# A change to a kernel

A Trainium2 kernel in raw Bass. Each change is traced through the code before it is run; then its result is given, and at the end why.

## The inputs

From the reference program:

~~~python
kernel_name = 'mk_xattn_ffn_d1_seqx_r4_7cec41'
~~~

The reference program's inputs, by name, type and shape:

~~~text
x: float32 [32, 256, 256]
ctx_1024: float32 [32, 77, 256]
mask_BxS2_bk0: bool [32, 77]
L0_xattn_ln_x_g: float32 [256]
L0_xattn_ln_x_b: float32 [256]
L0_xattn_ln_l_g: float32 [256]
L0_xattn_ln_l_b: float32 [256]
L0_xattn_q_gamma: float32 [64]
L0_xattn_k_gamma: float32 [64]
L0_xattn_W_q: float32 [256, 256]
L0_xattn_W_kv: float32 [256, 512]
L0_xattn_W_out: float32 [256, 256]
L0_xattn_b_out: float32 [256]
L0_ffn_gate_weight: float32 [8, 256]
L0_ffn_gate_bias: float32 [8]
L0_ffn_up_weights: float32 [8, 128, 256]
L0_ffn_down_weights: float32 [8, 256, 128]
L0_ffn_shared_up_weight: float32 [512, 256]
L0_ffn_shared_down_weight: float32 [256, 512]
~~~

## The kernel

This version passes the check below. Parts that the changes do not touch are left out, as marked.

~~~python
from contextlib import ExitStack
import concourse.bass as bass
from concourse import mybir
F32 = mybir.dt.float32
F32R = mybir.dt.float32r
U8 = mybir.dt.uint8
ALU = mybir.AluOpType
ACT = mybir.ActivationFunctionType
AX_X = mybir.AxisListType.X
LN_EPS = 1e-5
RMS_EPS = 1e-8
MASKED = 3.0e38
ROUTED_SCALE = 2.5
DMA = 16
def build(nc, x, ctx_in, mask, g_x, b_x, g_l, b_l, q_gamma, k_gamma, w_q, w_kv, w_out, b_out,
          gate_t, gate_bias, up_t, down_t, out):
    B, S, D = x.shape
    C = ctx_in.shape[1]
    P = 128
    DH = q_gamma.shape[0]
    H = D // DH
    T = S // P
    FT = D // P
    KEYS = S + C
    CH = 3
    KC = KEYS // CH
    KPAD = KEYS + KEYS % 2
    E = gate_t.shape[1]
    F = up_t.shape[1] // P
    FS = F - E
    PAIRS = F // 2
    SP_PAIRS = FS // 2
    U = T * H
    G = E // 4
    assert KC * CH == KEYS and KC <= P and D == 256 and S == 256 and 2 * DH == P and FS == 4
    ACC = 1 + 2 * E
    with ExitStack() as stack:
        def sb(name, shape, dt=F32):
            return stack.enter_context(nc.sbuf_tensor(name, shape, dt))
        def sem(name):
            return stack.enter_context(nc.semaphore(name))
        ident = sb("ident", [P, P])
# ... lines 43 to 49 left out
        gam_qk = sb("gam_qk", [P, 1])
# ... lines 51 to 80 left out
        k_scale = sb("k_scale", [KC, CH * H])
        k_rms = sb("k_rms", [KC, CH, D])
        v_sb = sb("v_sb", [KC, CH, D])
        k_hi, k_lo = sb("k_hi", [P, FT, KPAD], F32R), sb("k_lo", [P, FT, KPAD], F32R)
# ... lines 85 to 90 left out
        PT_RING = 3
# ... lines 92 to 127 left out
        HID_RING = 3
# ... lines 129 to 132 left out
        attn_ps = stack.enter_context(nc.psum_tensor("attn_ps", [P, 4, 512], F32))
        up_ps = stack.enter_context(nc.psum_tensor("up_ps", [P, 2, 512], F32))
        down_ps = stack.enter_context(nc.psum_tensor("down_ps", [P, 2, 512], F32))
# ... lines 136 to 148 left out
        k_sq_done, v_done, k_hi_done = sem("k_sq_done"), sem("v_done"), sem("k_hi_done")
# ... lines 150 to 154 left out
        k_sum_done, k_norm_done, k_rms_done, k_lo_done = sem("k_sum_done"), sem("k_norm_done"), sem("k_rms_done"), sem("k_lo_done")
        masked_done, neg_max_done = sem("masked_done"), sem("neg_max_done")
        row_inv_done, attn_done, at_lo_done, x1_done = sem("row_inv_done"), sem("attn_done"), sem("at_lo_done"), sem("x1_done")
        ln2_step, var2_done, x2_hat_done, x2_lo_done = sem("ln2_step"), sem("var2_done"), sem("x2_hat_done"), sem("x2_lo_done")
        logits_done, router_step = sem("logits_done"), sem("router_step")
        hid_hi_done, acc_done = sem("hid_hi_done"), sem("acc_done")
        rstd1_done, ln_lo_done, x_res_done = sem("rstd1_done"), sem("ln_lo_done"), sem("x_res_done")
        q_scale_done, k_scale_done, rstd2_done, hid_lo_done = sem("q_scale_done"), sem("k_scale_done"), sem("rstd2_done"), sem("hid_lo_done")
        PARTS = (slice(1, 3), slice(0, 1))
        K_ORDER = (1, 0, 2)
        LN1_STEPS = 2 * (T + 1)
        LN2_STEPS = 2 * T
        ROUTER_STEPS = 23
        block = stack.enter_context(nc.Block())
        def steps(eng, step):
            step(0, False, True)
            step(1, True, True)
            with eng.Fori(2, B - 1) as b:
                step(b, True, True)
            step(B - 1, True, False)
        @block.sync
        def _(sp):
            def load(b, first):
                if not first:
                    sp.wait_ge(x_hat_done, b)
                    sp.wait_ge(x_res_done, b)
                    sp.wait_ge(mask_done, b)
                sp.dma_start(x_in[:], x[b].rearrange("(t p) d -> p t d", p=P)).then_inc(x_loaded, DMA)
                sp.dma_start(c_in[:], ctx_in[b]).then_inc(c_loaded, DMA)
                sp.dma_start(mask_in[:], mask[b].partition_broadcast(P)).then_inc(mask_loaded, DMA)
            def store(b):
                sp.wait_ge(acc_done, b * ACC + ACC)
                sp.dma_start(out[b].rearrange("(t p) d -> p t d", p=P), acc[:]).then_inc(stored, DMA)
# ... lines 188 to 195 left out
            def step(b, experts, following):
                if following and not (isinstance(b, int) and b == 0):
                    load(b + 1, False)
                if experts:
                    store(b - 1)
# ... lines 201 to 204 left out
        def _(pe):
            def split_product(out_ap, stationary, moving, first, last):
                (s_hi, s_lo), (m_hi, m_lo) = stationary, moving
                nc.tensor.matmul(out_ap, s_hi, m_hi, start=first, stop=False)
                nc.tensor.matmul(out_ap, s_hi, m_lo, start=False, stop=False)
                return nc.tensor.matmul(out_ap, s_lo, m_hi, start=False, stop=last)
            def transpose_ln(b, experts):
                pe.wait_ge(x_hat_done, b + 1)
                if not (isinstance(b, int) and b == 0) and not experts:
                    pe.wait_ge(q_lo_done, b)
                    pe.wait_ge(q_norm_done, b)
                for ft in range(FT):
                    if experts:
                        pe.wait_ge(relu_done, (b - 2) * PAIRS + PAIRS - 1 + ft)
                    for t in range(T):
                        nc.tensor.transpose(up_ps[:, ft, t * P:(t + 1) * P], x_hat[:, t, ft * P:(ft + 1) * P], ident[:])
                    nc.tensor.transpose(up_ps[:, ft, S:KEYS], c_hat[:, ft * P:(ft + 1) * P],
                                        ident[0:C, 0:C]).then_inc(lnt_ps, 1)
            def project_q(b):
                for ft in range(FT):
                    for k in range(FT):
                        cols = slice(ft * P, (ft + 1) * P)
                        last = split_product(up_ps[:, 0, ft * S:(ft + 1) * S],
                                             (w_hi[:, k, cols], w_lo[:, k, cols]),
                                             (ln_hi[:, k, 0:S], ln_lo[:, k, 0:S]), k == 0, k == FT - 1)
                last.then_inc(q_ps, 1)
            def project_kv(b, c):
                if c == 1:
                    pe.wait_ge(ln_hi_done, (b + 1) * FT)
                    pe.wait_ge(ln_lo_done, (b + 1) * FT)
                if not (isinstance(b, int) and b == 0):
                    pe.wait_ge(pt_done, b * U - {1: 2, 2: 1, 0: 0}[c])
                rows = slice(c * KC, (c + 1) * KC)
                for k in range(FT):
                    last = split_product(attn_ps[0:KC, c, :], (ln_hi[:, k, rows], ln_lo[:, k, rows]),
                                         (w_hi[:, k, D:3 * D], w_lo[:, k, D:3 * D]), k == 0, k == FT - 1)
                last.then_inc(kv_ps, 1)
            def sum_q_squares(b, first):
                pe.wait_ge(q_sq_done, b + 1)
                if first:
                    pe.wait_ge(head_sel_done, 1)
                for t in range(T):
                    for ft in range(FT):
                        last = nc.tensor.matmul(up_ps[:, 1, t * H + 2 * ft:t * H + 2 * ft + 2],
                                                q_sq[:, ft, t * P:(t + 1) * P], head_sel[:], start=True, stop=True)
                last.then_inc(qn_ps, 1)
            def transpose_k(b):
                pe.wait_ge(v_done, b + 1)
                for i, c in enumerate(K_ORDER):
                    pe.wait_ge(k_rms_done, b * CH + max(i + 1, 2))
                    for ft in range(FT):
                        last = nc.tensor.transpose(attn_ps[:, ft, c * KC:(c + 1) * KC],
                                                   k_rms[:, c, ft * P:(ft + 1) * P], ident[0:KC, 0:KC])
                        if i == CH - 1:
                            last.then_inc(kt_ps, 1)
            def scores(b, u):
                t, h = divmod(u, H)
                if u < 2:
                    pe.wait_ge(k_hi_done, b * FT + u + 1)
                    pe.wait_ge(k_lo_done, b * FT + u + 1)
                elif u >= 3:
                    pe.wait_ge(masked_done, b * U + u - 2)
                ft, rows = h // 2, slice((h % 2) * DH, (h % 2 + 1) * DH)
                cols = slice(t * P, (t + 1) * P)
                split_product(attn_ps[:, u % 3, 0:KPAD], (q_hi[rows, ft, cols], q_lo[rows, ft, cols]),
                              (k_hi[rows, ft, :], k_lo[rows, ft, :]), True, True).then_inc(score_ps, 1)
            def transpose_probs(b, u):
                pe.wait_ge(prob_done, b * U + u + 1)
                if u < 3:
                    pe.wait_ge(masked_done, b * U + 6 + u)
                else:
                    pe.wait_ge(pt_done, b * U + u - 2)
                for c in range(CH):
                    last = nc.tensor.transpose(attn_ps[0:KC, (u + 2) % 3, c * P:(c + 1) * P],
                                               probs[:, u, c * KC:(c + 1) * KC], ident[:])
                last.then_inc(pt_ps, 1)
            def probs_times_v(b, u, first):
                if u == 0:
                    if not first:
                        pe.wait_ge(x2_lo_done, b)
                        pe.wait_ge(logits_done, b)
                pe.wait_ge(pt_done, b * U + u + 1)
                h = u % H
                for c in range(CH):
                    last = nc.tensor.matmul(attn_ps[:, 3, u * DH:(u + 1) * DH],
                                            probs_t[:, u % PT_RING, c * P:(c + 1) * P],
                                            v_sb[:, c, h * DH:(h + 1) * DH], start=(c == 0), stop=(c == CH - 1))
                last.then_inc(pv_ps, 1)
            def transpose_attn(b, following):
                pe.wait_ge(attn_done, b + 1)
                if following:
                    pe.wait_ge(ln_full_done, (b + 2) * FT)
                else:
                    pe.wait_ge(relu_done, b * PAIRS)
                for t in range(T):
                    for ft in range(FT):
                        last = nc.tensor.transpose(up_ps[:, 1, ft * S + t * P:ft * S + (t + 1) * P],
                                                   attn[:, t * H + 2 * ft:t * H + 2 * ft + 2, :], ident[:])
                last.then_inc(at_ps, 1)
            def project_out(b):
                pe.wait_ge(at_hi_done, b + 1)
                pe.wait_ge(at_lo_done, b + 1)
                for t in range(T):
                    for k in range(FT):
                        cols = slice(t * P, (t + 1) * P)
                        last = split_product(attn_ps[:, 3, t * D:(t + 1) * D], (at_hi[:, k, cols], at_lo[:, k, cols]),
                                             (w_hi[:, k, 3 * D:4 * D], w_lo[:, k, 3 * D:4 * D]), k == 0, k == FT - 1)
                last.then_inc(out_ps, 1)
            def transpose_x2(b):
                pe.wait_ge(x2_hat_done, b + 1)
                for t in range(T):
                    for ft in range(FT):
                        last = nc.tensor.transpose(attn_ps[:, 3, ft * S + t * P:ft * S + (t + 1) * P],
                                                   x2_hat[:, t, ft * P:(ft + 1) * P], ident[:])
                last.then_inc(x2t_ps, 1)
            def router(b):
                pe.wait_ge(x2_hi_done, b + 1)
                pe.wait_ge(x2_lo_done, b + 1)
                for t in range(T):
                    for k in range(FT):
                        rows = slice(t * P, (t + 1) * P)
                        nc.tensor.matmul(attn_ps[:, 3, 2 * t * E:2 * (t + 1) * E], x2_hi[:, k, rows],
                                         gate_parts[:, k, :], start=k == 0, stop=False)
                        last = nc.tensor.matmul(attn_ps[:, 3, 2 * t * E:(2 * t + 1) * E], x2_lo[:, k, rows],
                                                gate_parts[:, k, 0:E], start=False, stop=k == FT - 1)
                last.then_inc(logit_ps, 1)
            def up(b, p, first, following=True):
                if first and p == 0:
                    pe.wait_ge(w_lo_done, 3)
# ... lines 334 to 348 left out
            def hidden(f, t):
                cols = slice((f % 2) * S + t * P, (f % 2) * S + (t + 1) * P)
                slot = (f // 2) % HID_RING
                return hid_hi[:, slot, cols], hid_lo[:, slot, cols]
            def down_shared(b, t, first):
                if t == 0:
                    pe.wait_ge(hid_hi_done, b * PAIRS + SP_PAIRS)
                    pe.wait_ge(hid_lo_done, b * PAIRS + SP_PAIRS)
                    if not first:
                        pe.wait_ge(acc_done, b * ACC)
                for f in range(FS):
                    last = split_product(down_ps[:, 0, t * D:(t + 1) * D], hidden(f, t),
                                         (down_hi[:, f, :], down_lo[:, f, :]), f == 0, f == FS - 1)
                if t == T - 1:
                    last.then_inc(down_done, 1)
            def down_expert(b, e, first):
                f = FS + e
                pe.wait_ge(hid_hi_done, b * PAIRS + f // 2 + 1)
                pe.wait_ge(hid_lo_done, b * PAIRS + f // 2 + 1)
                if e > 0:
                    pe.wait_ge(acc_done, b * ACC + 2 * e - 1)
                elif not first:
                    pe.wait_ge(acc_done, b * ACC - 2)
                for t in range(T):
                    last = split_product(down_ps[:, (e + 1) % 2, t * D:(t + 1) * D], hidden(f, t),
                                         (down_hi[:, f, :], down_lo[:, f, :]), True, True)
                last.then_inc(down_done, 1)
            def step(b, experts, following):
                first = isinstance(b, int) and b == 0
                f, f_first = (b - 1, isinstance(b, int) and b == 1)
                def ffn(what, n):
                    if experts:
                        if what == "up":
                            up(f, n, f_first)
                        elif what == "shared":
                            down_shared(f, n, f_first)
                        else:
                            down_expert(f, n, f_first)
# ... lines 387 to 418 left out
                ffn("up", 5)
                probs_times_v(b, 4, first)
                ffn("down", 3)
                if following:
                    transpose_ln(b + 1, experts)
                probs_times_v(b, 5, first)
                transpose_probs(b, 6)
                ffn("down", 4)
                transpose_probs(b, 7)
                probs_times_v(b, 6, first)
                probs_times_v(b, 7, first)
                if following:
                    project_kv(b + 1, 1)
                transpose_attn(b, following)
                if following:
                    project_kv(b + 1, 2)
                ffn("down", 5)
                project_out(b)
                if following:
                    project_kv(b + 1, 0)
                    project_q(b + 1)
                ffn("down", 6)
                ffn("down", 7)
                transpose_x2(b)
            pe.wait_ge(consts, 1)
            transpose_ln(0, False)
# ... lines 445 to 466 left out
        def _(act):
            def split_hi(n, dst, src):
                nc.scalar.activation(dst, src, ACT.Copy).then_inc(w_hi_done, 1)
            def ln_full(b, first):
                if not first:
                    act.wait_ge(ln_hi_done, b * FT)
                    act.wait_ge(ln_lo_done, b * FT)
                for ft in range(FT):
                    act.wait_ge(lnt_ps, b * FT + ft + 1)
                    for k, cols in enumerate((slice(0, S), slice(S, KEYS))):
                        last = nc.scalar.activation(ln_t[:, ft, cols], up_ps[:, ft, cols], ACT.Identity,
                                                    bias=ln_b[:, k, ft:ft + 1], scale=ln_g[:, k, ft:ft + 1])
                    last.then_inc(ln_full_done, 1)
            def q_out(b, first):
                act.wait_ge(q_ps, b + 1)
                if not first:
                    act.wait_ge(score_ps, b * U)
                    act.wait_ge(qn_ps, b)
                qv = up_ps[:, 0, :].rearrange("p (f s) -> p f s", f=FT)
                nc.scalar.activation(q_hi[:], qv, ACT.Copy).then_inc(q_hi_done, 1)
                nc.scalar.activation(q_sq[:], qv, ACT.Square).then_inc(q_sq_done, 1)
            def k_squares(b, part, first):
                act.wait_ge(kv_ps, b * CH + 2 + part)
                if not first:
                    act.wait_ge(k_sum_done, b * 2)
                nc.scalar.activation(k_sq[:, PARTS[part], :], attn_ps[0:KC, PARTS[part], 0:D],
                                     ACT.Square).then_inc(k_sq_done, 1)
            def v_out(b, first):
                if not first:
                    act.wait_ge(pv_ps, b * U)
                nc.scalar.activation(v_sb[:], attn_ps[0:KC, 0:CH, D:2 * D], ACT.Copy).then_inc(v_done, 1)
            def k_high(b, first):
                for ft in range(FT):
                    act.wait_ge(kt_ps, b * FT + ft + 1)
                    if not first:
                        act.wait_ge(score_ps, b * U)
                    nc.scalar.activation(k_hi[:, ft, 0:KEYS], attn_ps[:, ft, 0:KEYS], ACT.Copy,
                                         scale=gam_qk[:]).then_inc(k_hi_done, 1)
            def softmax(b, u, first):
                act.wait_ge(neg_max_done, b * T + u // H + 1)
                if not first:
                    act.wait_ge(pt_ps, b * U - U + u + 1)
                    act.wait_ge(row_inv_done, b)
                nc.scalar.activation(probs[:, u, :], masked[:, u, :], ACT.Exp, bias=neg_max[:, u:u + 1],
                                     scale=q_scale[:, u:u + 1], accum_out=row_sum[:, u:u + 1]).then_inc(prob_done, 1)
            def pt_out(b, u, first):
                act.wait_ge(pt_ps, b * U + u + 1)
                if not first or u >= PT_RING:
                    act.wait_ge(pv_ps, b * U + u + 1 - PT_RING)
                nc.scalar.activation(probs_t[:, u % PT_RING, :], attn_ps[0:KC, (u + 2) % 3, 0:CH * P],
                                     ACT.Copy).then_inc(pt_done, 1)
            def attn_high(b, first):
                act.wait_ge(at_ps, b + 1)
                if not first:
                    act.wait_ge(out_ps, b)
                nc.scalar.activation(at_hi[:], up_ps[:, 1, :].rearrange("p (f s) -> p f s", f=FT),
                                     ACT.Copy).then_inc(at_hi_done, 1)
            def x2_high(b, first):
                act.wait_ge(x2t_ps, b + 1)
                if not first:
                    act.wait_ge(up_done, b * PAIRS)
                nc.scalar.activation(x2_hi[:], attn_ps[:, 3, :].rearrange("p (f s) -> p f s", f=FT),
                                     ACT.Copy).then_inc(x2_hi_done, 1)
            def router_exp(b, first):
                act.wait_ge(logits_done, b + 1)
                if not first:
                    act.wait_ge(router_step, (b - 1) * ROUTER_STEPS + 1)
                nc.scalar.activation(exp_neg[:], logits[:], ACT.Exp, scale=-1.0).then_inc(exp_neg_done, 1)
            def hidden(b, p, first):
                act.wait_ge(up_done, b * PAIRS + p + 1)
                nc.scalar.activation(relu_sb[:, p % 2, :], up_ps[:, p % 2, :], ACT.Relu).then_inc(relu_done, 1)
                act.wait_ge(relu_done, b * PAIRS + p + 1)
                if not first or p >= 2:
                    act.wait_ge(hid_hi_done, b * PAIRS + p - 1)
                    act.wait_ge(hid_lo_done, b * PAIRS + p - 1)
                nc.scalar.activation(relu2[:, p % 2, :], relu_sb[:, p % 2, :], ACT.Square).then_inc(relu2_done, 1)
            def step(b, experts, following):
# ... lines 544 to 558 left out
                for u in range(4):
                    softmax(b, u, first)
                pt_out(b, 0, first)
                ffn(3)
                pt_out(b, 1, first)
                softmax(b, 4, first)
                pt_out(b, 2, first)
                softmax(b, 5, first)
                ffn(4)
                softmax(b, 6, first)
                softmax(b, 7, first)
                pt_out(b, 3, first)
                pt_out(b, 4, first)
                pt_out(b, 5, first)
                ffn(5)
                if following:
                    ln_full(b + 1, False)
                pt_out(b, 6, first)
                pt_out(b, 7, first)
                attn_high(b, first)
                if following:
                    k_squares(b + 1, 0, False)
                    k_squares(b + 1, 1, False)
                    v_out(b + 1, False)
                    q_out(b + 1, False)
                x2_high(b, first)
            act.wait_ge(weights_in, 4 * DMA)
            nc.scalar.activation(gate_parts[:, :, 0:E], gate_stage[:], ACT.Copy)
            split_hi(0, w_hi[:], w_stage[:])
            act.wait_ge(vectors_in, 10 * DMA)
            ln_full(0, True)
            k_squares(0, 0, True)
            k_squares(0, 1, True)
            v_out(0, True)
            q_out(0, True)
            steps(act, step)
            hidden(B - 1, 0, False)
            router_exp(B - 1, False)
            for p in range(1, PAIRS):
                hidden(B - 1, p, False)
        @block.vector
        def _(dve):
            def carry():
                nc.vector.memset(carrier[:], 0.0)
            def layer_norm1(b, first):
# ... lines 604 to 612 left out
                dve.wait_ge(ln1_step, k + T + 1)
                nc.vector.tensor_scalar(mask_row[:, S:KEYS], mask_in[:], -1.0, MASKED, ALU.add, ALU.mult).then_inc(mask_done, 1)
                if first:
                    dve.wait_ge(zeroed, 1)
# ... lines 617 to 622 left out
                nc.vector.tensor_scalar(var1[:, 0:T], mv1[:, 0:T, 1], 1.0 + LN_EPS, LN_EPS * LN_EPS, ALU.mult, ALU.add)
                nc.vector.tensor_scalar(var1[0:C, T:T + 1], mv1[0:C, T, 1:2], LN_EPS, None, ALU.add).then_inc(var1_done, 1)
            def normalize1(b, first):
                dve.wait_ge(rstd1_done, b + 1)
                if not first:
                    dve.wait_ge(lnt_ps, b * FT)
                for t in range(T):
                    nc.vector.tensor_scalar(x_hat[:, t, :], x_in[:, t, :], mv1[:, t, 0:1], rstd1[:, t:t + 1],
                                            ALU.subtract, ALU.mult)
                nc.vector.tensor_scalar(c_hat[:], c_in[:], mv1[0:C, T, 0:1], rstd1[0:C, T:T + 1],
                                        ALU.subtract, ALU.mult).then_inc(x_hat_done, 1)
            def ln_high(b, first):
                if not first:
                    dve.wait_ge(q_ps, b)
                for ft in range(FT):
                    dve.wait_ge(ln_full_done, b * FT + ft + 1)
                    nc.vector.tensor_copy(ln_hi[:, ft, :], ln_t[:, ft, :]).then_inc(ln_hi_done, 1)
            def q_low(b):
                dve.wait_ge(q_hi_done, b + 1)
                dve.wait_ge(q_sq_done, b + 1)
                nc.vector.tensor_tensor(q_lo[:], up_ps[:, 0, :].rearrange("p (f s) -> p f s", f=FT), q_hi[:],
                                        ALU.subtract).then_inc(q_lo_done, 1)
            def q_norms(b, first):
                dve.wait_ge(qn_ps, b + 1)
                if not first:
                    dve.wait_ge(q_scale_done, b)
                nc.vector.tensor_scalar(q_norm[:], up_ps[:, 1, 0:U], DH * RMS_EPS * RMS_EPS, None,
                                        ALU.max).then_inc(q_norm_done, 1)
            def k_norms(b, part, first):
                cs = PARTS[part]
                cols = slice(cs.start * H, cs.stop * H)
                dve.wait_ge(k_sq_done, b * 2 + part + 1)
                nc.vector.tensor_reduce(k_sum[:, cols], k_sq[:, cs, :].rearrange("p c (h d) -> p (c h) d", d=DH), AX_X,
                                        ALU.add).then_inc(k_sum_done, 1)
                dve.wait_ge(k_sum_done, b * 2 + part + 1)
                if not first:
                    dve.wait_ge(k_scale_done, b * 2)
                nc.vector.tensor_scalar(k_norm[:, cols], k_sum[:, cols], 1.0 / DH, RMS_EPS * RMS_EPS, ALU.mult,
                                        ALU.max).then_inc(k_norm_done, 1)
            def k_normalize(b, c, first):
                dve.wait_ge(k_scale_done, b * 2 + (2 if c == 0 else 1))
                dve.wait_ge(v_done, b + 1)
                if not first:
                    dve.wait_ge(kt_ps, b * FT)
                nc.vector.tensor_tensor(
                    k_rms[:, c, :].rearrange("p (h d) -> p h d", d=DH),
                    attn_ps[0:KC, c, 0:D].rearrange("p (h d) -> p h d", d=DH),
                    k_scale[:, c * H:(c + 1) * H].unsqueeze(2).to_broadcast([KC, H, DH]),
                    ALU.mult).then_inc(k_rms_done, 1)
            def k_low(b, ft):
                dve.wait_ge(k_hi_done, b * FT + ft + 1)
                nc.vector.scalar_tensor_tensor(k_lo[:, ft, 0:KEYS], attn_ps[:, ft, 0:KEYS], gam_qk[:],
                                               k_hi[:, ft, 0:KEYS], ALU.mult, ALU.subtract).then_inc(k_lo_done, 1)
            def mask_scores(b, u, first):
                if u % 2 == 0:
                    dve.wait_ge(score_ps, b * U + u + 2)
                    if not first:
                        dve.wait_ge(prob_done, b * U - U + u + 2)
                    if u == 0:
                        dve.wait_ge(mask_done, b + 1)
                    carry()
                nc.vector.tensor_tensor_reduce(masked[:, u, :], attn_ps[:, u % 3, 0:KEYS], mask_row[:], 1.0, -MASKED,
                                               ALU.add, ALU.max, row_max[:, u:u + 1]).then_inc(masked_done, 1)
            def negate_max(b, t):
                cols = slice(t * H, (t + 1) * H)
                dve.wait_ge(masked_done, b * U + (t + 1) * H)
                dve.wait_ge(q_scale_done, b + 1)
                nc.vector.scalar_tensor_tensor(neg_max[:, cols], row_max[:, cols], -1.0, q_scale[:, cols],
                                               ALU.mult, ALU.mult).then_inc(neg_max_done, 1)
            def invert_sums(b):
                dve.wait_ge(prob_done, b * U + U)
                nc.vector.reciprocal(row_inv[:], row_sum[:]).then_inc(row_inv_done, 1)
            def attn_out(b, first):
                dve.wait_ge(row_inv_done, b + 1)
                dve.wait_ge(pv_ps, b * U + U)
                if not first:
                    dve.wait_ge(at_ps, b)
                nc.vector.tensor_tensor(attn[:], attn_ps[:, 3, :].rearrange("p (u d) -> p u d", d=DH),
                                        row_inv[:].unsqueeze(2).to_broadcast([P, U, DH]), ALU.mult).then_inc(attn_done, 1)
            def attn_low(b):
                dve.wait_ge(at_hi_done, b + 1)
                nc.vector.tensor_tensor(at_lo[:], up_ps[:, 1, :].rearrange("p (f s) -> p f s", f=FT), at_hi[:],
                                        ALU.subtract).then_inc(at_lo_done, 1)
            def layer_norm2(b, first):
                k = b * LN2_STEPS
                dve.wait_ge(out_ps, b + 1)
                dve.wait_ge(x_res_done, b + 1)
                nc.vector.tensor_tensor(x1[:], attn_ps[:, 3, :].rearrange("p (t d) -> p t d", d=D), x_res[:],
                                        ALU.add).then_inc(x1_done, 1)
                dve.wait_ge(x1_done, b + 1)
                for t in range(T):
                    nc.vector.bn_stats(stats2[:, t, :], x1[:, t, :]).then_inc(ln2_step, 1)
                dve.wait_ge(ln2_step, k + T)
                carry()
                for t in range(T):
                    nc.vector.bn_aggr(mv2[:, t, :], stats2[:, t, :]).then_inc(ln2_step, 1)
                dve.wait_ge(ln2_step, k + LN2_STEPS)
                if not first:
                    dve.wait_ge(rstd2_done, b)
                nc.vector.tensor_scalar(var2[:], mv2[:, :, 1], LN_EPS, None, ALU.add).then_inc(var2_done, 1)
            def normalize2(b, first):
                dve.wait_ge(rstd2_done, b + 1)
                if not first:
                    dve.wait_ge(x2t_ps, b)
                for t in range(T):
                    last = nc.vector.tensor_scalar(x2_hat[:, t, :], x1[:, t, :], mv2[:, t, 0:1], rstd2[:, t:t + 1],
                                                   ALU.subtract, ALU.mult)
                last.then_inc(x2_hat_done, 1)
            def x2_low(b):
                dve.wait_ge(x2_hi_done, b + 1)
                nc.vector.tensor_tensor(x2_lo[:], attn_ps[:, 3, :].rearrange("p (f s) -> p f s", f=FT), x2_hi[:],
                                        ALU.subtract).then_inc(x2_lo_done, 1)
            def route(b, *levels):
                for level in levels:
                    route_level(b, level)
            def route_level(b, level):
# ... lines 739 to 795 left out
                elif level == 16:
                    nc.vector.tensor_scalar(pick_eps[:], pick_sum[:], 1e-20, None, ALU.add).then_inc(router_step, 1)
                elif level == 17:
                    nc.vector.reciprocal(pick_inv[:], pick_eps[:]).then_inc(router_step, 1)
                elif level == 18:
                    nc.vector.scalar_tensor_tensor(route_w[:], picked[:], ROUTED_SCALE,
                                                   pick_inv[:].unsqueeze(2).to_broadcast([P, T, E]),
                                                   ALU.mult, ALU.mult).then_inc(router_step, 1)
            def hidden_high(b, p, first):
                dve.wait_ge(relu2_done, b * PAIRS + p + 1)
                used = {0: -4, 1: -2, 2: 0, 3: 1, 4: 1, 5: 3}[p]
                if p >= HID_RING or not first:
                    dve.wait_ge(down_done, b * (E + 1) + used)
                nc.vector.tensor_copy(hid_hi[:, p % HID_RING, :], relu2[:, p % 2, :]).then_inc(hid_hi_done, 1)
            def add_shared(b, first):
                dve.wait_ge(down_done, b * (E + 1) + 1)
                if not first:
                    dve.wait_ge(stored, b * DMA)
                nc.vector.tensor_tensor(acc[:], down_ps[:, 0, :].rearrange("p (t d) -> p t d", d=D), x1[:],
                                        ALU.add).then_inc(acc_done, 1)
            def add_expert(b, e):
                dve.wait_ge(down_done, b * (E + 1) + e + 2)
                if e == 0:
                    dve.wait_ge(router_step, b * ROUTER_STEPS + ROUTER_STEPS)
                for t in range(T):
                    dve.wait_ge(acc_done, b * ACC + (2 * e + t if e else 1))
                    nc.vector.scalar_tensor_tensor(acc[:, t, :], down_ps[:, (e + 1) % 2, t * D:(t + 1) * D],
                                                   route_w[:, t, e:e + 1], acc[:, t, :], ALU.mult,
                                                   ALU.add).then_inc(acc_done, 1)
            def split_lo(dst, src, hi):
                nc.vector.tensor_tensor(dst, src, hi, ALU.subtract).then_inc(w_lo_done, 1)
            def step(b, experts, following):
                first = isinstance(b, int) and b == 0
                f, f_first = b - 1, isinstance(b, int) and b == 1
                def high(p):
                    if experts:
                        hidden_high(f, p, f_first)
                def add(e):
                    if experts:
                        add_expert(f, e)
                def routing(*levels):
                    if experts:
                        route(f, *levels)
                k_low(b, 0)
                k_low(b, 1)
                high(0)
                high(1)
                routing(0, 1, 2, 3)
                if first:
                    dve.wait_ge(w_hi_done, 2)
                    split_lo(up_lo[:], up_stage[:], up_hi[:])
                    dve.wait_ge(w_hi_done, 3)
                    split_lo(down_lo[:], down_stage[:], down_hi[:])
                mask_scores(b, 0, first)
                mask_scores(b, 1, first)
                routing(4, 5, 6)
                mask_scores(b, 2, first)
                mask_scores(b, 3, first)
                routing(7)
                negate_max(b, 0)
                routing(8)
                high(2)
                routing(9, 10)
                mask_scores(b, 4, first)
                mask_scores(b, 5, first)
# ... lines 861 to 878 left out
                high(4)
                add(2)
                high(5)
                add(3)
                if following:
                    ln_high(b + 1, False)
                invert_sums(b)
                add(4)
                attn_out(b, first)
                attn_low(b)
                if following:
                    k_norms(b + 1, 0, False)
                add(5)
                layer_norm2(b, first)
                if following:
                    k_norms(b + 1, 1, False)
                normalize2(b, first)
                if following:
                    for c in K_ORDER:
                        k_normalize(b + 1, c, False)
                    q_low(b + 1)
                x2_low(b)
                add(6)
                if following:
                    q_norms(b + 1, False)
                add(7)
            for h in range(2):
                for block_head in range(2):
                    last = nc.vector.memset(head_sel[h * DH:(h + 1) * DH, block_head:block_head + 1], float(h == block_head))
            last.then_inc(head_sel_done, 1)
            layer_norm1(0, True)
            dve.wait_ge(vectors_in, 10 * DMA)
            nc.vector.tensor_tensor(gam_qk[:], gam_q[:], gam_k[:], ALU.mult).then_inc(gamma_done, 1)
            normalize1(0, True)
            dve.wait_ge(w_hi_done, 1)
            nc.vector.tensor_tensor(gate_parts[:, :, E:2 * E], gate_stage[:], gate_parts[:, :, 0:E], ALU.subtract)
            split_lo(w_lo[:], w_stage[:], w_hi[:])
            ln_high(0, True)
            k_norms(0, 0, True)
            k_norms(0, 1, True)
            for c in K_ORDER:
                k_normalize(0, c, True)
            q_low(0)
            q_norms(0, True)
            dve.wait_ge(gamma_done, 1)
            steps(dve, step)
            f = B - 1
            hidden_high(f, 0, False)
            route(f, *range(10))
            hidden_high(f, 1, False)
            route(f, *range(10, 19))
# ... lines 930 to 941 left out
        def _(pool):
            def inverse_root(dst, src, done):
                nc.gpsimd.tensor_tensor(dst, src, minus_half[0:src.shape[0], 0:src.shape[1]], ALU.pow).then_inc(done, 1)
            def rstd_first(b, first):
                pool.wait_ge(var1_done, b + 1)
                if not first:
                    pool.wait_ge(x_hat_done, b)
                inverse_root(rstd1[:], var1[:], rstd1_done)
            def ln_low(b):
                for ft in range(FT):
                    pool.wait_ge(ln_hi_done, b * FT + ft + 1)
                    nc.gpsimd.tensor_tensor(ln_lo[:, ft, :], ln_t[:, ft, :], ln_hi[:, ft, :],
                                            ALU.subtract).then_inc(ln_lo_done, 1)
            def residual(b, first):
                pool.wait_ge(x_loaded, b * DMA + DMA)
                if not first:
                    pool.wait_ge(x1_done, b)
                nc.gpsimd.tensor_tensor(x_res[:], x_in[:], bout_row[:].unsqueeze(1).to_broadcast([P, T, D]),
                                        ALU.add).then_inc(x_res_done, 1)
            def q_scales(b, first):
                pool.wait_ge(q_norm_done, b + 1)
                if not first:
                    pool.wait_ge(prob_done, b * U)
                inverse_root(q_scale[:], q_norm[:], q_scale_done)
            def k_scales(b, part, first):
                cols = slice(PARTS[part].start * H, PARTS[part].stop * H)
                pool.wait_ge(k_norm_done, b * 2 + part + 1)
                if not first:
                    pool.wait_ge(k_rms_done, b * CH)
                inverse_root(k_scale[:, cols], k_norm[:, cols], k_scale_done)
            def rstd_second(b, first):
                pool.wait_ge(var2_done, b + 1)
                if not first:
                    pool.wait_ge(x2_hat_done, b)
                inverse_root(rstd2[:], var2[:], rstd2_done)
            def hidden_low(b, p):
                pool.wait_ge(hid_hi_done, b * PAIRS + p + 1)
                nc.gpsimd.tensor_tensor(hid_lo[:, p % HID_RING, :], relu2[:, p % 2, :], hid_hi[:, p % HID_RING, :],
                                        ALU.subtract).then_inc(hid_lo_done, 1)
            def step(b, experts, following):
                first = isinstance(b, int) and b == 0
                def low(p):
                    if experts:
                        hidden_low(b - 1, p)
# ... lines 986 to 999 left out
            for dst, src in ((ln_g[:, 0, :], g_l), (ln_g[:, 1, :], g_x), (ln_b[:, 0, :], b_l), (ln_b[:, 1, :], b_x)):
                pool.dma_start(dst, src).then_inc(vectors_in, DMA)
            for h in range(2):
                rows = slice(h * DH, (h + 1) * DH)
                pool.dma_start(gam_q[rows, :], q_gamma.rearrange("(d a) -> d a", a=1)).then_inc(vectors_in, DMA)
                pool.dma_start(gam_k[rows, :], k_gamma.rearrange("(d a) -> d a", a=1)).then_inc(vectors_in, DMA)
            pool.dma_start(bout_row[:], b_out.partition_broadcast(P)).then_inc(vectors_in, DMA)
            pool.dma_start(gbias[:], gate_bias.partition_broadcast(P)).then_inc(vectors_in, DMA)
            nc.gpsimd.memset(minus_half[:], -0.5)
            nc.gpsimd.memset(mask_row[:, 0:S], 0.0)
# ... lines 1010 to 1013 left out
            nc.gpsimd.memset(lower[:], 0.0).then_inc(zeroed, 1)
            pool.wait_ge(zeroed, 2)
            for e in range(1, E):
                nc.gpsimd.memset(lower[:, e, 0:e], 1.0)
# ... lines 1018 to 1028 left out
_INS = ["x", "ctx", "mask", "g_x", "b_x", "g_l", "b_l", "q_gamma", "k_gamma", "w_q", "w_kv", "w_out", "b_out",
        "gate_t", "gate_bias", "up_t", "down_t"]
def kernel(x, ctx_1024, mask_BxS2_bk0, L0_xattn_ln_x_g, L0_xattn_ln_x_b, L0_xattn_ln_l_g, L0_xattn_ln_l_b,
# ... lines 1032 to 1038 left out
    up, down = np.asarray(L0_ffn_up_weights), np.asarray(L0_ffn_down_weights)
# ... lines 1040 to 1049 left out
    for name, a in zip(_INS, given):
        a = np.ascontiguousarray(a)
        arrays[f"in_{name}"] = a
        args.append(nc.dram_tensor(f"in_{name}", a.shape, mybir.dt.from_np(a.dtype), kind="ExternalInput").ap())
    out = nc.dram_tensor("out", x.shape, mybir.dt.float32, kind="ExternalOutput").ap()
# ... lines 1055 to 1058 left out
~~~

## The check

Each version is built for the chip and then run in the instruction-level simulator with its race detector on. The run must end, and the outputs must be finite and agree with the reference within bounds. A version can fail by a data race, a semaphore race, a deadlock, NaN or inf, wrong values, a read of memory that it has not written, or a refusal by the build. The simulator fills memory that was never written with NaN and refuses most reads of bytes that still belong to an earlier tile.

## Change 1, to the kernel above

~~~diff
--- before.py
+++ after.py
@@ -161,7 +161,6 @@
         rstd1_done, ln_lo_done, x_res_done = sem("rstd1_done"), sem("ln_lo_done"), sem("x_res_done")
         q_scale_done, k_scale_done, rstd2_done, hid_lo_done = sem("q_scale_done"), sem("k_scale_done"), sem("rstd2_done"), sem("hid_lo_done")
         PARTS = (slice(1, 3), slice(0, 1))
-        K_ORDER = (1, 0, 2)
         LN1_STEPS = 2 * (T + 1)
         LN2_STEPS = 2 * T
         ROUTER_STEPS = 23
@@ -249,13 +248,15 @@
                                                 q_sq[:, ft, t * P:(t + 1) * P], head_sel[:], start=True, stop=True)
                 last.then_inc(qn_ps, 1)
             def transpose_k(b):
-                pe.wait_ge(v_done, b + 1)
-                for i, c in enumerate(K_ORDER):
-                    pe.wait_ge(k_rms_done, b * CH + max(i + 1, 2))
+                for part in range(2):
+                    pe.wait_ge(k_rms_done, b * 2 + part + 1)
+                    if part == 0:
+                        pe.wait_ge(v_done, b * 2 + 1)
                     for ft in range(FT):
-                        last = nc.tensor.transpose(attn_ps[:, ft, c * KC:(c + 1) * KC],
-                                                   k_rms[:, c, ft * P:(ft + 1) * P], ident[0:KC, 0:KC])
-                        if i == CH - 1:
+                        for c in range(PARTS[part].start, PARTS[part].stop):
+                            last = nc.tensor.transpose(attn_ps[:, 1 + ft, c * KC:(c + 1) * KC],
+                                                       k_rms[:, c, ft * P:(ft + 1) * P], ident[0:KC, 0:KC])
+                        if part == 1:
                             last.then_inc(kt_ps, 1)
             def scores(b, u):
                 t, h = divmod(u, H)
@@ -283,6 +284,7 @@
                     if not first:
                         pe.wait_ge(x2_lo_done, b)
                         pe.wait_ge(logits_done, b)
+                    pe.wait_ge(v_done, b * 2 + 2)
                 pe.wait_ge(pt_done, b * U + u + 1)
                 h = u % H
                 for c in range(CH):
@@ -425,6 +427,7 @@
                 transpose_probs(b, 6)
                 ffn("down", 4)
                 transpose_probs(b, 7)
+                ffn("down", 5)
                 probs_times_v(b, 6, first)
                 probs_times_v(b, 7, first)
                 if following:
@@ -432,7 +435,6 @@
                 transpose_attn(b, following)
                 if following:
                     project_kv(b + 1, 2)
-                ffn("down", 5)
                 project_out(b)
                 if following:
                     project_kv(b + 1, 0)
@@ -491,16 +493,17 @@
                     act.wait_ge(k_sum_done, b * 2)
                 nc.scalar.activation(k_sq[:, PARTS[part], :], attn_ps[0:KC, PARTS[part], 0:D],
                                      ACT.Square).then_inc(k_sq_done, 1)
-            def v_out(b, first):
+            def v_out(b, part, first):
                 if not first:
                     act.wait_ge(pv_ps, b * U)
-                nc.scalar.activation(v_sb[:], attn_ps[0:KC, 0:CH, D:2 * D], ACT.Copy).then_inc(v_done, 1)
+                nc.scalar.activation(v_sb[:, PARTS[part], :], attn_ps[0:KC, PARTS[part], D:2 * D],
+                                     ACT.Copy).then_inc(v_done, 1)
             def k_high(b, first):
                 for ft in range(FT):
                     act.wait_ge(kt_ps, b * FT + ft + 1)
                     if not first:
                         act.wait_ge(score_ps, b * U)
-                    nc.scalar.activation(k_hi[:, ft, 0:KEYS], attn_ps[:, ft, 0:KEYS], ACT.Copy,
+                    nc.scalar.activation(k_hi[:, ft, 0:KEYS], attn_ps[:, 1 + ft, 0:KEYS], ACT.Copy,
                                          scale=gam_qk[:]).then_inc(k_hi_done, 1)
             def softmax(b, u, first):
                 act.wait_ge(neg_max_done, b * T + u // H + 1)
@@ -565,10 +568,10 @@
                 pt_out(b, 2, first)
                 softmax(b, 5, first)
                 ffn(4)
+                pt_out(b, 3, first)
                 softmax(b, 6, first)
+                pt_out(b, 4, first)
                 softmax(b, 7, first)
-                pt_out(b, 3, first)
-                pt_out(b, 4, first)
                 pt_out(b, 5, first)
                 ffn(5)
                 if following:
@@ -577,9 +580,9 @@
                 pt_out(b, 7, first)
                 attn_high(b, first)
                 if following:
-                    k_squares(b + 1, 0, False)
-                    k_squares(b + 1, 1, False)
-                    v_out(b + 1, False)
+                    for part in range(2):
+                        k_squares(b + 1, part, False)
+                        v_out(b + 1, part, False)
                     q_out(b + 1, False)
                 x2_high(b, first)
             act.wait_ge(weights_in, 4 * DMA)
@@ -587,9 +590,9 @@
             split_hi(0, w_hi[:], w_stage[:])
             act.wait_ge(vectors_in, 10 * DMA)
             ln_full(0, True)
-            k_squares(0, 0, True)
-            k_squares(0, 1, True)
-            v_out(0, True)
+            for part in range(2):
+                k_squares(0, part, True)
+                v_out(0, part, True)
             q_out(0, True)
             steps(act, step)
             hidden(B - 1, 0, False)
@@ -659,19 +662,21 @@
                     dve.wait_ge(k_scale_done, b * 2)
                 nc.vector.tensor_scalar(k_norm[:, cols], k_sum[:, cols], 1.0 / DH, RMS_EPS * RMS_EPS, ALU.mult,
                                         ALU.max).then_inc(k_norm_done, 1)
-            def k_normalize(b, c, first):
-                dve.wait_ge(k_scale_done, b * 2 + (2 if c == 0 else 1))
-                dve.wait_ge(v_done, b + 1)
+            def k_normalize(b, part, first):
+                cs = PARTS[part]
+                n = cs.stop - cs.start
+                dve.wait_ge(k_scale_done, b * 2 + part + 1)
+                dve.wait_ge(v_done, b * 2 + part + 1)
                 if not first:
                     dve.wait_ge(kt_ps, b * FT)
                 nc.vector.tensor_tensor(
-                    k_rms[:, c, :].rearrange("p (h d) -> p h d", d=DH),
-                    attn_ps[0:KC, c, 0:D].rearrange("p (h d) -> p h d", d=DH),
-                    k_scale[:, c * H:(c + 1) * H].unsqueeze(2).to_broadcast([KC, H, DH]),
-                    ALU.mult).then_inc(k_rms_done, 1)
+                    k_rms[:, cs, :].rearrange("p c (h d) -> p c h d", d=DH),
+                    attn_ps[0:KC, cs, 0:D].rearrange("p c (h d) -> p c h d", d=DH),
+                    k_scale[:, cs.start * H:cs.stop * H].rearrange("p (c h) -> p c h", c=n).unsqueeze(3)
+                    .to_broadcast([KC, n, H, DH]), ALU.mult).then_inc(k_rms_done, 1)
             def k_low(b, ft):
                 dve.wait_ge(k_hi_done, b * FT + ft + 1)
-                nc.vector.scalar_tensor_tensor(k_lo[:, ft, 0:KEYS], attn_ps[:, ft, 0:KEYS], gam_qk[:],
+                nc.vector.scalar_tensor_tensor(k_lo[:, ft, 0:KEYS], attn_ps[:, 1 + ft, 0:KEYS], gam_qk[:],
                                                k_hi[:, ft, 0:KEYS], ALU.mult, ALU.subtract).then_inc(k_lo_done, 1)
             def mask_scores(b, u, first):
                 if u % 2 == 0:
@@ -840,7 +845,7 @@
                 k_low(b, 1)
                 high(0)
                 high(1)
-                routing(0, 1, 2, 3)
+                routing(0)
                 if first:
                     dve.wait_ge(w_hi_done, 2)
                     split_lo(up_lo[:], up_stage[:], up_hi[:])
@@ -848,7 +853,7 @@
                     split_lo(down_lo[:], down_stage[:], down_hi[:])
                 mask_scores(b, 0, first)
                 mask_scores(b, 1, first)
-                routing(4, 5, 6)
+                routing(1, 2, 3, 4, 5, 6)
                 mask_scores(b, 2, first)
                 mask_scores(b, 3, first)
                 routing(7)
@@ -885,17 +890,17 @@
                 invert_sums(b)
                 add(4)
                 attn_out(b, first)
+                add(5)
                 attn_low(b)
                 if following:
                     k_norms(b + 1, 0, False)
-                add(5)
                 layer_norm2(b, first)
                 if following:
                     k_norms(b + 1, 1, False)
+                    k_normalize(b + 1, 0, False)
                 normalize2(b, first)
                 if following:
-                    for c in K_ORDER:
-                        k_normalize(b + 1, c, False)
+                    k_normalize(b + 1, 1, False)
                     q_low(b + 1)
                 x2_low(b)
                 add(6)
@@ -916,8 +921,8 @@
             ln_high(0, True)
             k_norms(0, 0, True)
             k_norms(0, 1, True)
-            for c in K_ORDER:
-                k_normalize(0, c, True)
+            k_normalize(0, 0, True)
+            k_normalize(0, 1, True)
             q_low(0)
             q_norms(0, True)
             dve.wait_ge(gamma_done, 1)
~~~

### Trace

1. The diff in order:
 - K_ORDER is removed. PARTS = (slice(1,3), slice(0,1)) stays.
 - transpose_k: loops over two parts, waits `k_rms_done >= b*2+part+1` and `v_done >= b*2+1`, and targets attn_ps banks 1 and 2 (`1 + ft`) instead of 0 and 1.
 - probs_times_v: at u == 0 adds `v_done >= b*2+2`.
 - PE step: down 5 moves ahead of probs_times_v 6.
 - v_out: takes a part, so v_done rises by 2 per batch. It touches v_sb and attn_ps columns D:2D.
 - k_high and k_low: read bank 1+ft.
 - ACT step: pt_out 3 and 4 are interleaved with softmax 6 and 7. k_squares and v_out alternate by part, also in the prologue.
 - k_normalize: takes a part, with one instruction for chunks 1-2 and one for chunk 0. k_rms_done rises by 2 per batch.
 - DVE step: routing levels 1-3 move later, add(5) moves before attn_low, and k_normalize part 0 moves before normalize2. The prologue follows the same split.

2. Does anything still name K_ORDER? Its printed uses were in transpose_k, the DVE step and the DVE prologue. All three are rewritten.

3. PSUM banks of transpose_k, batch 0. Part 0 writes banks 1 and 2. Their readers are k_squares part 0, v_out part 0 and k_normalize part 0. k_normalize part 0 waits `k_scale_done >= 1`, which descends from k_sq_done 1, and `v_done >= 1`. PE waits for k_rms_done 1 and v_done 1. ACT's v_out part 1 may still be reading, but it reads bank 0, which transpose_k no longer writes. No overlap.

4. Next writers of those banks. k_high(ft) waits `kt_ps >= b*2+ft+1`, incremented on the part-1 transpose of that ft. PE matmuls and transposes complete in program order, so the part-0 columns of that ft are in too. ACT can read bank 1 while PE writes bank 2. scores(0) writes bank 0, which needs k_normalize part 1 and v_out part 1 finished. It waits on k_hi_done, which follows kt_ps, which follows k_rms_done 2, and the DVE instruction behind that waited `v_done >= 2`. scores(1) writes bank 1 after k_hi_done 2 and k_lo_done 2, and scores(2) follows on bank 2, whose ft=1 readers are among those counts. Closed.

5. k_normalize shapes. For part 0, n = 2: k_rms is [KC,2,H,DH], attn_ps is bank stride 512 by D = 256 contiguous, and k_scale columns H:3H are viewed as c by h with a stride-0 last dimension. Chunk c occupies columns c*H:(c+1)*H, so chunks 1 and 2 match. For part 1, n = 1 uses columns 0:H. There are three free dimensions per operand, and adjacent ones fold together. It has one PSUM tensor input and one SBUF input, which is legal on VectorE.

6. v_sb readers. probs_times_v(b,0) reads all chunks and waits for v_done b*2+2. The later u follow it on PE. The rewrite of v_sb for b+1 waits `pv_ps >= (b+1)*U`. The printed waits on v_done are all in the new unit of two.

7. down 5 earlier on PE. It waits `acc_done >= b*ACC + 2*5-1` = +9. acc_done reaches 1 (add_shared) plus 2 per expert, so add(3) gives 9. DVE reaches add(3) before invert_sums and needs nothing later from PE for it. The hidden wait is p = 9//2 = 4, so count 5, and high(4) precedes it on DVE. DVE add(5) waits for down_done +7, which PE issues before probs_times_v 6. attn_out needs pv_ps +8, and PE gets there without attn_low. No cycle.

8. ACT reorder. pt_out(3) waits pt_ps 4 and pv_ps 1; pt_out(4) waits pt_ps 5 and pv_ps 2. transpose_probs(4) needs prob_done 5 and pt_done 3, both before these points. The PE order around them is partly left out in step, so nothing further is claimed.

9. DVE moves. k_normalize(b+1,0) ahead of normalize2(b) needs v_done part 0, which ACT produces after attn_high once project_kv chunks 1 and 2 finish. PE issues those before transpose_x2, so normalize2 is not required. The router levels are in omitted lines of route_level.

10. Now every reader of k_rms_done, since its unit changed from 3 to 2 per batch. transpose_k is converted. The Pool engine also has one, in k_scales, which the diff does not touch:
 `if not first: pool.wait_ge(k_rms_done, b * CH)` with CH = 3.
 Does it hold? For batch 0 first is true and there is no wait. For batch 1, part 0, it waits for k_rms_done >= 3. Batch 0 supplies k_normalize(0,0) and k_normalize(0,1), total 2.

11. Can a third increment arrive first? It is k_normalize(1,0) on DVE, in step(0) with following true. That waits `k_scale_done >= 1*2+0+1` = 3. k_scale_done is incremented only by the inverse_root in k_scales: batch 0 gives 2, and the third is the very instruction held behind k_rms_done >= 3. Pool waits for DVE and DVE waits for Pool.

12. Could the call for batch 1 pass first as true and skip the wait? The Pool step is partly left out, but the other engines pass False for every b+1 helper, and k_scales has the parameter to guard k_scale reuse from batch 1 on. The steps helper runs step(0, False, True) and step(1, True, True), so batch 1 exists. In the old code three increments per batch made b*3 exact; now even a later batch falls further behind (batch 2 wants 6 against 4).

13. What stalls with it. DVE stops at k_normalize(1,0), before normalize2(0), so x2_hat_done never reaches 1 and PE stops at transpose_x2(0). ACT stops at x2_high(0) on x2t_ps. Nothing else increments k_rms_done.

14. Ranking. The bank moves, the v_done split and the expert move close by their waits. The stale `b * CH` in k_scales is certain on every schedule and is met in the first step, once batch 1's keys are to be normalised. No printed race comes before it. The run is forecast to stop with Pool and DVE waiting on each other.

Verdict before the run: it deadlocks (chance of passing: 3 in 100).

### Result

The version deadlocked.

~~~text
DeadlockException: Deadlock detected!
simulate(): machine quiescent with 16 timeline(s) still parked — deadlock:
  Core 0: PL waits for DVE, DVE waits for PL.
  The program has branches, so an instruction said to be still to come may never run.
  Core 0: PL is stuck at I-3370 (TensorTensor, kernel.py:949): k_rms_done (Sem150) is 2 and must be >= 3. DVE I-2443 (TensorTensor, kernel.py:672) would add 1, but comes 1 instruction after I-2442, where DVE is stuck; 5 more instructions would add to it.
  Core 0: DVE is stuck at I-2442 (EventSemaphore, just before kernel.py:672): k_scale_done (Sem170) is 2 and must be >= 3. PL I-3370 (TensorTensor, kernel.py:949) would add 1, but PL is stuck at it; 5 more instructions would add to it.
~~~

## Trying a fix

Steps 10 and 11 found this fault. PL at I-3370 (kernel.py:949) holds `k_rms_done` 2 against 3; DVE before kernel.py:672 holds `k_scale_done` 2 against 3. The wait in `k_scales` must count two `k_normalize` increments per batch. No other printed wait keeps the old unit.

~~~diff
--- before.py
+++ after.py
@@ -973,5 +973,5 @@
                 pool.wait_ge(k_norm_done, b * 2 + part + 1)
                 if not first:
-                    pool.wait_ge(k_rms_done, b * CH)
+                    pool.wait_ge(k_rms_done, b * 2)
                 inverse_root(k_scale[:, cols], k_norm[:, cols], k_scale_done)
             def rstd_second(b, first):
~~~

With `b * 2`, batch 1 needs exactly the two increments of batch 0, so Pool computes its scales and DVE reaches `k_normalize(1, 0)`. The wait still covers both readers of `k_scale` from the batch before. The remaining risk is a second fault in the moved router levels, the earlier `pt_out` calls or the bank shift, which partly rest on left-out lines. The printed waits around them close, so a pass is more likely than not. Chance of passing: 88 in 100.

The patched version passed the check.

The run confirms that `b * 2` removes the deadlock and that no second fault shows in the simulator; the patched version was not run on a chip. The patch cures the fault and gives up no part of the change. For part 0 it asks slightly more than the reuse needs, since `k_normalize(b - 1, 0)` alone reads those columns, but the kernel before the change also waited there for the whole batch.

## Why change 1 failed

The rule that decides the case is the code's own arithmetic: a wait written as batches times increments per batch marks the end of those batches only while that factor equals the increments made in each batch. Before the change, three `k_normalize` calls per batch made `b * CH` exact. The semaphore counts are program logic, so a chip would hang too (not run); the Trainium skill's page "Debugging Trainium Hangs" lists an unsatisfiable set of semaphore waits as a cause.

The trace in hindsight. The forecast of the trace was right, and steps 10 and 11 decided it.

Step 8 misstates a number, without effect on the verdict. It says that transpose_probs(4) "needs prob_done 5 and pt_done 3"; for batch 0, `pe.wait_ge(pt_done, b * U + u - 2)` gives 2.

Step 12 infers the `first` argument of a Pool call in left-out lines, and step 8 leaves the PE order open for the same reason. The first result settles the former: Pool did wait for 3. The bank moves, the `v_done` split and the earlier down 5 stand unchanged in the patched version, which passed; that settles them for the simulator only.

To carry over. When a change merges or splits the instructions that increment a semaphore, recompute every wait on it on all engines, including those in helpers the diff does not touch, starting with the first batch whose wait is not skipped.
